# A change to a kernel

A Trainium2 kernel in Tile. Each change is traced through the code before it is run; then its result is given, and at the end why.

## The inputs

From the reference program:

~~~python
kernel_name = 'mk_gnn_resnorm_d2_gnn_r16_6e7d3a'
~~~

The reference program's inputs, by name, type and shape:

~~~text
x: float32 [6250, 256]
src: int32 [100000]
dst: int32 [100000]
edge_attr_64: float32 [100000, 64]
L0_gnn_theta_w: float32 [256, 256]
L0_gnn_theta_b: float32 [256]
L0_gnn_phi_w: float32 [256, 256]
L0_gnn_phi_b: float32 [256]
L1_gnn_W_in: float32 [256, 256]
L1_gnn_b_in: float32 [256]
L1_gnn_W_u0: float32 [320, 256]
L1_gnn_b_u0: float32 [256]
L1_gnn_W_u1: float32 [320, 256]
L1_gnn_b_u1: float32 [256]
L1_gnn_W_ro: float32 [256, 256]
L1_gnn_b_ro: float32 [256]
~~~

## The kernel

This version passes the check below. Parts that the changes do not touch are left out, as marked.

~~~python
from contextlib import ExitStack
import concourse.bass as bass
import concourse.tile as tile
from concourse import mybir
from concourse._compat import with_exitstack
from concourse.ap import dram_disjoint_views
F32 = mybir.dt.float32
BF16 = mybir.dt.bfloat16
I32 = mybir.dt.int32
AF = mybir.ActivationFunctionType
OP = mybir.AluOpType
AX = mybir.AxisListType
PSUM = bass.MemoryType.PSUM
DRAM = bass.MemoryType.DRAM
P = 128
N = 6250
D = 256
DE = 64
E = 100000
NT = 49
K = 8
GE = P * K
NG = -(-E // GE)
EP = NG * GE
STEPS = EP // P
W = DE + 2
PAD = P * NT - 1
BIG = 1.7e38
EPS = 1e-5
BLOCKS = [56] * 12 + [48, 32, 16, 8, 6]
NB = len(BLOCKS)
FS = sum(BLOCKS)
FE = P * FS
FIRST = [sum(BLOCKS[:b]) for b in range(NB)]
PART = 7
ROWS = P * NT
AHEAD = 2 * K
KEPT = 7
SLACK = 600
def span(t):
    def near(n, off):
        p = E * (min(n, N) / N) ** 0.5 + off
        return max(b for b in range(NB) if P * FIRST[b] <= max(p, 0))
    return near(P * t, -SLACK), near(P * (t + 1), SLACK)
SPAN = [span(t) for t in range(NT)]
@with_exitstack
def any_order(
    ctx: ExitStack, tc: tile.TileContext, x, xT, src, dst, he, th_wT, th_b, ph_wT, ph_b,
    w_in, b_in, w_u0, b_u0, w_u1, b_u1, w_ro, b_ro, out,
):
    nc = tc.nc
    const = ctx.enter_context(tc.tile_pool(name="any_const", bufs=1))
    dram = ctx.enter_context(tc.tile_pool(name="any_dram", bufs=1, space=DRAM))
    psum = ctx.enter_context(tc.tile_pool(name="any_psum", bufs=2, space=PSUM))
    jmp = const.tile([P, P], I32)
    nc.gpsimd.iota(jmp, pattern=[[1, P]], base=0, channel_multiplier=-1)
    ident = const.tile([P, P], F32)
    nc.vector.tensor_scalar(ident, jmp, 0.0, None, OP.is_equal)
    below = const.tile([P, P], F32)
    nc.vector.tensor_scalar(below, jmp, 0.0, None, OP.is_lt)
    above = const.tile([P, P], F32)
    nc.vector.tensor_scalar(above, jmp, 0.0, None, OP.is_gt)
    part_i = const.tile([P, 1], I32)
    nc.gpsimd.iota(part_i, pattern=[[0, 1]], base=0, channel_multiplier=1)
    part = const.tile([P, 1], F32)
    nc.vector.tensor_copy(part, part_i)
    col_i = const.tile([P, P], I32)
    nc.gpsimd.iota(col_i, pattern=[[1, P]], base=0, channel_multiplier=0)
    col = const.tile([P, P], BF16)
    nc.vector.tensor_copy(col, col_i)
    ones = const.tile([P, NT], F32)
    nc.vector.memset(ones, 1.0)
    eps = const.tile([P, 1], F32)
    nc.vector.memset(eps, EPS)
    low = const.tile([P, D], F32)
    nc.vector.memset(low, -BIG)
    rows = nc.dram_tensor("any_rows", [EP, W], F32, kind="Internal").ap()
    ways = dram_disjoint_views(rows, K)
    S = dram.tile([EP, D], F32, name="S_any")
    table = [dram.tile([N, D], F32, name=f"any_table{r}") for r in range(3)]
    carry = [dram.tile([P + 1, D], F32, name=f"any_carry{r}") for r in range(3)]
    for r in range(3):
        nc.scalar.dma_start(carry[r][P:P + 1, :], low[0:1, :])
    has = const.tile([P, NT], F32)
    end_i = const.tile([P, NT], I32)
    car_i = const.tile([P, NT], I32)
    lim = const.tile([P, STEPS], F32)
    lim2 = const.tile([P, P], F32)
    order = const.tile([P, STEPS, 2], I32)
    def height(t):
        return min(P, N - t * P)
    def broadcast(v, name):
        t = const.tile([P, D], F32, name=name)
        nc.scalar.dma_start(t, v.partition_broadcast(P))
        return t
    def weight(w, name):
        t = const.tile([P, 2, D], F32, name=name)
        nc.scalar.dma_start(t, w.rearrange("(k p) f -> p k f", p=P))
        return t
    tb = broadcast(th_b, "tb")
    pb = broadcast(ph_b, "pb")
# ... lines 102 to 108 left out
    thph = const.tile([P, 2, 2, D], F32)
# ... lines 110 to 112 left out
    whe = []
    for r, w in enumerate((w_u0, w_u1)):
        t = const.tile([P, 2, D], F32, name=f"whe{r}")
# ... lines 116 to 119 left out
    with tc.tile_pool(name="any_sort1", bufs=1) as one, tc.tile_pool(name="any_sort", bufs=2) as pool:
        full = NG - 1
        rest = (E - full * GE) // K
        d_i = one.tile([P, NG, K], I32)
        s_i = one.tile([P, NG, K], I32)
# ... lines 125 to 129 left out
        d_f = one.tile([P, NG * K], F32)
        nc.vector.tensor_copy(d_f, d_i.rearrange("p g j -> p (g j)"))
        bits = one.tile([P, NG * K], I32)
        lo = one.tile([P, NG * K], BF16)
        hi = one.tile([P, NG * K], BF16)
# ... lines 135 to 138 left out
        def one_hot(g):
            cut = slice(g * K, (g + 1) * K)
            ol = pool.tile([P, K, P], BF16, name="ol")
            nc.vector.tensor_tensor(ol, col.unsqueeze(1).to_broadcast([P, K, P]),
                                    lo[:, cut].unsqueeze(2).to_broadcast([P, K, P]), OP.is_equal)
            oh = pool.tile([P, K, NT], BF16, name="oh")
            nc.vector.tensor_tensor(oh, col[:, :NT].unsqueeze(1).to_broadcast([P, K, NT]),
                                    hi[:, cut].unsqueeze(2).to_broadcast([P, K, NT]), OP.is_equal)
            return ol, oh
        hist = psum.tile([P, 512], F32, tag="a", name="hist")
# ... lines 149 to 153 left out
        cnt = one.tile([P, NT], F32)
        nc.vector.tensor_copy(cnt, hist[:, :NT])
        nc.vector.tensor_scalar(has, cnt, 0.0, None, OP.is_gt)
        incl = one.tile([P, NT], F32)
        nc.vector.tensor_tensor_scan(incl, ones, cnt, 0.0, OP.mult, OP.add)
        before = psum.tile([P, 512], F32, tag="a", name="before")
        nc.tensor.matmul(before[:, :1], above, incl[:, NT - 1:NT], start=True, stop=True)
        base0 = one.tile([P, 1], F32)
        nc.vector.tensor_copy(base0, before[:, :1])
        stop = one.tile([P, NT], F32)
        nc.vector.tensor_scalar(stop, incl, base0, None, OP.add)
        start = one.tile([P, NT], F32)
        nc.vector.tensor_sub(start, stop, cnt)
        end = one.tile([P, NT], F32)
        nc.vector.tensor_scalar(end, stop, -1.0, 0.0, OP.add, OP.max)
        nc.vector.tensor_copy(end_i, end)
        quot_i = one.tile([P, NT], I32)
        nc.vector.tensor_scalar(quot_i, end, 1.0 / STEPS, None, OP.mult)
        owner = one.tile([P, NT], F32)
        nc.vector.tensor_copy(owner, quot_i)
        fix = one.tile([P, NT], F32)
        over = one.tile([P, NT], F32)
# ... lines 176 to 181 left out
        cross = one.tile([P, NT], F32)
        nc.vector.scalar_tensor_tensor(cross, owner, float(STEPS), start, OP.mult, OP.is_gt)
        which = one.tile([P, NT], F32)
        nc.vector.scalar_tensor_tensor(which, owner, -1.0 - P, cross, OP.add, OP.mult)
        nc.vector.tensor_scalar(car_i, which, float(P), None, OP.add)
        T = pool.tile([P, K + 1, NT], F32, name="T")
        nc.vector.tensor_copy(T[:, 0, :], start)
        for g in range(NG):
            n = P if g < full else rest
            row = pool.tile([P, GE], I32, name="row")
# ... lines 192 to 194 left out
            line = pool.tile([P, K, W], F32, name="line", bufs=4)
# ... lines 196 to 202 left out
            row_lo = pool.tile([P, GE], I32, name="row_lo")
            nc.vector.tensor_scalar(row_lo, row, P - 1, None, OP.bitwise_and)
            olT = pool.tile([P, K, P], F32, name="olT")
            nc.vector.tensor_scalar(olT, row_lo.rearrange("p (q j) -> p j q", j=K), part, None, OP.is_equal)
            delta = psum.tile([P, 512], F32, tag="b", name="delta")
# ... lines 208 to 211 left out
            look = psum.tile([P, 512], F32, tag="c", name="look", bufs=4)
            for j in range(K):
                nc.tensor.matmul(look[:, j * NT:(j + 1) * NT], olT[:, j, :], T[:, j, :], start=True, stop=True)
            if g < full:
                T_next = pool.tile([P, K + 1, NT], F32, name="T")
                nc.vector.tensor_copy(T_next[:, 0, :], T[:, K, :])
                T = T_next
            rank = pool.tile([P, K], F32, name="rank")
            same = pool.tile([P, P], F32, name="same")
# ... lines 221 to 224 left out
            pick = pool.tile([P, K, NT], F32, name="pick")
            nc.vector.tensor_tensor(pick, look[:, :K * NT].rearrange("p (j t) -> p j t", j=K), oh, OP.mult)
            base = pool.tile([P, K], F32, name="base")
            nc.vector.tensor_reduce(base, pick, AX.X, OP.add)
            pos = pool.tile([P, K], I32, name="pos", bufs=4)
# ... lines 230 to 236 left out
        keep = one.tile([P, STEPS], F32)
# ... lines 238 to 240 left out
        whole = one.tile([P, 1], F32)
        nc.vector.tensor_reduce(whole, keep, AX.X, OP.min)
        last = one.tile([P, 1], I32)
        nc.vector.memset(last, -1)
        nc.sync.dma_start(last[1:, :], rows_i.rearrange("(p s) w -> p s w", p=P)[:P - 1, STEPS - 1, DE + 1:])
        link = one.tile([P, 1], F32)
# ... lines 247 to 249 left out
        link_p = psum.tile([P, 512], F32, tag="a", name="link_p")
        nc.tensor.transpose(link_p[:, :P], link.to_broadcast([P, P]), ident)
        nc.vector.tensor_copy(lim2, link_p[:, :P])
    node = ctx.enter_context(tc.tile_pool(name="any_node", bufs=1))
    x_sb = node.tile([P, NT, D], F32)
    h_sb = node.tile([P, NT, D], F32)
    early = ctx.enter_context(tc.tile_pool(name="any_early", bufs=1))
    for t in range(NT):
        n = height(t)
        nc.scalar.dma_start(x_sb[:n, t, :], x[t * P:t * P + n, :])
        xt = early.tile([P, 2, P], F32, name="xt", bufs=2)
        nc.scalar.dma_start(xt[:, :, :n], xT.rearrange("(k p) n -> p k n", p=P)[:, :, t * P:t * P + n])
        ps = psum.tile([P, 512], F32, tag="c", name="ps0", bufs=4)
# ... lines 263 to 265 left out
        g0 = early.tile([P, D], F32, name="g", bufs=2)
# ... lines 267 to 269 left out
    work = ctx.enter_context(tc.tile_pool(name="any_work", bufs=2))
    def edges(r):
# ... lines 272 to 274 left out
        for c in range(STEPS // K):
            run = work.tile([P, K, D], F32, name="run", bufs=2)
# ... lines 277 to 281 left out
            if r > 0:
                hr = work.tile([P, K, DE], F32, name="hr", bufs=3)
                nc.scalar.dma_start(hr, R_v[:, c * K:(c + 1) * K, :DE])
                hp = psum.tile([P, 512], F32, tag="a", name="hp")
                for q in range(K // 2):
                    nc.tensor.transpose(hp[:, q * P:(q + 1) * P], hr[:, 2 * q:2 * q + 2, :].rearrange("p s f -> p (s f)"), ident)
                hT = work.tile([P, K // 2, P], F32, name="hT")
                nc.scalar.copy(hT.rearrange("p q e -> p (q e)"), hp)
                for q in range(K // 2):
                    ps = psum.tile([P, 512], F32, tag="c", name="psh", bufs=4)
# ... lines 292 to 302 left out
        lp = psum.tile([P, 512], F32, tag="b", name="lp")
        for k in range(2):
            nc.tensor.transpose(lp[:, k * P:(k + 1) * P], prev[:, k * P:(k + 1) * P], ident)
        cT = work.tile([P, 2, P], F32, name="cT")
        for k in range(2):
            nc.vector.tensor_tensor_scan(cT[:, k, :], lim2, lp[:, k * P:(k + 1) * P], -BIG, OP.min, OP.max)
        cp = psum.tile([P, 512], F32, tag="b", name="cp")
        for k in range(2):
            nc.tensor.transpose(cp[:, k * P:(k + 1) * P], cT[:, k, :], ident)
        cs = work.tile([P, D], F32, name="cs")
        nc.vector.tensor_copy(cs, cp[:, :D])
        nc.sync.dma_start(carry[r][:P, :], cs)
    def best(r, t, n):
        m = work.tile([P, D], F32, name="m", bufs=3)
        nc.gpsimd.indirect_dma_start(out=m[:n], out_offset=None, in_=S,
                                     in_offset=bass.IndirectOffsetOnAxis(ap=end_i[:n, t:t + 1], axis=0))
        v = work.tile([P, D], F32, name="v", bufs=3)
        nc.gpsimd.indirect_dma_start(out=v[:n], out_offset=None, in_=carry[r],
                                     in_offset=bass.IndirectOffsetOnAxis(ap=car_i[:n, t:t + 1], axis=0))
        nc.vector.tensor_max(m[:n], m[:n], v[:n])
        return m
    def norm(dest, a, n):
        st = work.tile([P, nc.vector.BN_STATS_DIM], F32, name="st")
        nc.vector.bn_stats(st[:n], a)
        mv = work.tile([P, nc.vector.BN_AGGR_DIM], F32, name="mv")
        nc.vector.bn_aggr(mv[:n], st[:n])
        sd = work.tile([P, 1], F32, name="sd")
        nc.scalar.activation(sd[:n], mv[:n, 1:2], AF.Sqrt, bias=eps[:n])
        rs = work.tile([P, 1], F32, name="rs")
        nc.vector.reciprocal(rs[:n], sd[:n])
        nc.vector.tensor_scalar(dest, a, mv[:n, 0:1], rs[:n], OP.subtract, OP.mult)
    def project(a, n, w):
        tp = psum.tile([P, 512], F32, tag="b", name="tp")
        for k in range(2):
            nc.tensor.transpose(tp[:, k * P:k * P + n], a[:, k * P:(k + 1) * P], ident[:n, :n])
        aT = work.tile([P, 2, P], F32, name="aT", bufs=3)
        nc.scalar.copy(aT[:, :, :n], tp[:, :2 * P].rearrange("p (k e) -> p k e", k=2)[:, :, :n])
        ps = psum.tile([P, 512], F32, tag="c", name="psp", bufs=4)
        for k in range(2):
            nc.tensor.matmul(ps[:n, :D], aT[:, k, :n], w[:, k, :], start=(k == 0), stop=(k == 1))
        return ps[:n, :D]
    def to_table(r, t, n):
        ps = project(h_sb[:n, t, :], n, wu[r - 1])
        g1 = work.tile([P, D], F32, name="g", bufs=3)
        nc.vector.tensor_add(g1[:n], ps, bu[r - 1][:n])
        nc.scalar.dma_start(table[r][t * P:t * P + n, :], g1[:n])
    edges(0)
    for t in range(NT):
        n = height(t)
        m = best(0, t, n)
        nc.vector.tensor_add(m[:n], m[:n], h_sb[:n, t, :])
        nc.vector.tensor_scalar(m[:n], m[:n], 0.0, has[:n, t:t + 1], OP.max, OP.mult)
        nc.vector.tensor_add(m[:n], m[:n], x_sb[:n, t, :])
        norm(x_sb[:n, t, :], m[:n], n)
        ps = project(x_sb[:n, t, :], n, win_sb)
        nc.vector.tensor_add(h_sb[:n, t, :], ps, bin_sb[:n])
        to_table(1, t, n)
    for r in (1, 2):
        edges(r)
        for t in range(NT):
            n = height(t)
            m = best(r, t, n)
            nc.vector.tensor_scalar(m[:n], m[:n], 0.0, has[:n, t:t + 1], OP.max, OP.mult)
            nc.vector.tensor_add(h_sb[:n, t, :], h_sb[:n, t, :], m[:n])
            if r == 1:
                to_table(2, t, n)
            else:
                ps = project(h_sb[:n, t, :], n, wro_sb)
                o = work.tile([P, D], F32, name="g", bufs=3)
                nc.vector.tensor_add(o[:n], ps, bro[:n])
                nc.vector.scalar_tensor_tensor(o[:n], o[:n], 0.0, x_sb[:n, t, :], OP.max, OP.add)
                y = work.tile([P, D], F32, name="y")
                norm(y[:n], o[:n], n)
                nc.sync.dma_start(out[t * P:t * P + n, :], y[:n])
@with_exitstack
def gnn_kernel(
    ctx: ExitStack, tc: tile.TileContext, x, xT, src, dst, he, th_wT, th_b, ph_wT, ph_b,
    w_in, b_in, w_u0, b_u0, w_u1, b_u1, w_ro, b_ro, pos, heT, xTn, xn, w_inT, out,
):
    nc = tc.nc
    const = ctx.enter_context(tc.tile_pool(name="const", bufs=1))
    dram = ctx.enter_context(tc.tile_pool(name="dram", bufs=1, space=DRAM))
    table = [dram.tile([ROWS, D], F32, name=f"table{r}") for r in range(3)]
    jmp = const.tile([P, P], I32)
    nc.gpsimd.iota(jmp, pattern=[[1, P]], base=0, channel_multiplier=-1)
    ident = const.tile([P, P], F32)
    nc.vector.tensor_scalar(ident, jmp, 0.0, None, OP.is_equal)
    above = const.tile([P, P], F32)
    nc.vector.tensor_scalar(above, jmp, 0.0, None, OP.is_gt)
    every = const.tile([P, P], F32)
    nc.vector.memset(every, 1.0)
    col_i = const.tile([P, P], I32)
    nc.gpsimd.iota(col_i, pattern=[[1, P]], base=0, channel_multiplier=0)
    col = const.tile([P, P], BF16)
    nc.vector.tensor_copy(col, col_i)
    col_f = const.tile([P, P], F32)
    nc.vector.tensor_copy(col_f, col_i)
    floor = const.tile([1, NB], F32)
    nc.vector.memset(floor, 0.0)
    ceil = const.tile([1, NB], F32)
# ... lines 403 to 410 left out
    ends_sb = const.tile([P, 4, NB], I32)
    fd, pd, ld, nd = (ends_sb[:, i, :] for i in range(4))
    s_s = const.tile([P, FS], I32)
    whole = const.tile([P, NB], F32)
    lim = const.tile([P, FS], F32)
    breaks = const.tile([P, 1], I32)
    lo = const.tile([P, FS], BF16)
    hi = const.tile([P, FS], BF16)
    with tc.manual_schedule(), tc.tile_pool(name="pro", bufs=2) as pro, \
            tc.tile_pool(name="pro_ps", bufs=4, space=PSUM) as pps:
        wd = pro.tile([P, 2, D], F32, name="wd", bufs=1)
        wt = pro.tile([P, 2, D], F32, name="wt", bufs=1)
        nc.sync.dma_start(wd, ph_wT.rearrange("(k p) f -> p k f", p=P))
        nc.scalar.dma_start(wt, th_wT.rearrange("(k p) f -> p k f", p=P))
        dp = pro.tile([P, 2 * FS], I32, name="dp", bufs=1)
        d_s, p_s = dp[:, :FS], dp[:, FS:]
        parts = []
        for g in range(NT // PART):
            xg = pro.tile([P, 2, PART * P], F32, name="xg", bufs=NT // PART)
            nc.sync.dma_start(xg, xTn[:, :, g * PART * P:(g + 1) * PART * P])
            parts.append(xg)
            if g == 0:
                nc.sync.dma_start(dp, pos[:, 4 * NB:4 * NB + 2 * FS])
                nc.sync.dma_start(ends_sb.rearrange("p a b -> p (a b)"), pos[:, :4 * NB])
        nc.sync.dma_start(s_s, pos[:, 4 * NB + 2 * FS:])
        nc.vector.tensor_sub(wd, wd, wt)
        def check():
            down = pro.tile([P, FS], F32, name="down", bufs=1)
            nc.vector.tensor_tensor(down, p_s, d_s, OP.is_gt)
            downs = pro.tile([P, 1], F32, name="downs", bufs=1)
            nc.vector.tensor_reduce(downs, down, AX.X, OP.max)
            out_of = pro.tile([1, 2, NB], F32, name="out_of", bufs=1)
            nc.vector.tensor_tensor(out_of[:, 0, :], fd[0:1, :], floor, OP.is_lt)
            nc.vector.tensor_tensor(out_of[:, 1, :], fd[0:1, :], ceil, OP.is_gt)
            bad = pro.tile([1, 1], F32, name="bad", bufs=1)
            nc.vector.tensor_reduce(bad, out_of.rearrange("p a b -> p (a b)"), AX.X, OP.max)
            nc.vector.tensor_max(downs[0:1, :], downs[0:1, :], bad)
            breaks_p = pps.tile([P, 512], F32, name="breaks_p", bufs=1)
            nc.tensor.matmul(breaks_p[:, :1], every, downs, start=True, stop=True)
            nc.vector.tensor_copy(breaks, breaks_p[:, :1])
            keep = pro.tile([P, FS], F32, name="down", bufs=1)
            nc.vector.tensor_tensor(keep, p_s, d_s, OP.is_equal)
            alike = BLOCKS.count(BLOCKS[0])
            nc.vector.tensor_reduce(whole[:, :alike], keep[:, :alike * BLOCKS[0]].rearrange(
                "p (b s) -> p b s", s=BLOCKS[0]), AX.X, OP.min)
            for b in range(alike, NB):
                nc.vector.tensor_reduce(whole[:, b:b + 1], keep[:, FIRST[b]:FIRST[b] + BLOCKS[b]], AX.X, OP.min)
            nc.vector.tensor_scalar(lim, keep, 2.0 * BIG, -BIG, OP.mult, OP.add)
            bits = pro.tile([P, FS], I32, name="bits", bufs=1)
            nc.vector.tensor_scalar(bits, d_s, P - 1, None, OP.bitwise_and)
# ... lines 461 to 463 left out
        for g, xg in enumerate(parts):
            g0 = pro.tile([P, PART, D], F32, name="g0", bufs=3)
            for i in range(0, PART, 2):
                w = min(2, PART - i)
                ps = pps.tile([P, 512], F32, name="ps0")
                for q in range(w):
                    for k in range(2):
                        nc.tensor.matmul(ps[:, q * D:(q + 1) * D], xg[:, k, (i + q) * P:(i + q + 1) * P], wd[:, k, :],
                                         start=(k == 0), stop=(k == 1))
                put = g0[:, i:i + w, :].rearrange("p a f -> p (a f)")
                nc.scalar.copy(put, ps[:, :w * D])
            nc.sync.dma_start(table[0][g * PART * P:(g + 1) * PART * P, :].rearrange("(a p) f -> p a f", p=P), g0)
            if g == 0:
                check()
    bad = nc.values_load(breaks[0:1, 0:1], min_val=0, max_val=P)
    with tc.If(bad > 0) as cmp:
        any_order(tc, x, xT, src, dst, he, th_wT, th_b, ph_wT, ph_b, w_in, b_in, w_u0, b_u0, w_u1, b_u1,
                  w_ro, b_ro, out)
    with cmp.Else():
        in_order(tc, locals())
@with_exitstack
def in_order(ctx: ExitStack, tc: tile.TileContext, g):
    nc = tc.nc
    table, ident, above, every, col, col_f = (g[n] for n in ("table", "ident", "above", "every", "col", "col_f"))
    whole, lim, lo, hi, s_s, fd, pd, ld, nd = (g[n] for n in ("whole", "lim", "lo", "hi", "s_s", "fd", "pd", "ld", "nd"))
    heT, xTn, xn, out = (g[n] for n in ("heT", "xTn", "xn", "out"))
    ctx.enter_context(tc.manual_schedule())
    one = ctx.enter_context(tc.tile_pool(name="one", bufs=1))
    work = ctx.enter_context(tc.tile_pool(name="work", bufs=2))
    psum = ctx.enter_context(tc.tile_pool(name="psum", bufs=2, space=PSUM))
    S = [dram_disjoint_views(nc.dram_tensor(f"S{r}", [FE, D], F32, kind="Internal").ap(), 2) for r in range(3)]
    x_sb = one.tile([P, NT, D], F32, name="x_sb")
    h_sb = one.tile([P, NT, D], F32, name="h_sb")
    has = one.tile([P, NT], F32, name="has")
    end_i = one.tile([P, NT], I32, name="end_i")
    eps = one.tile([P, 1], F32, name="eps")
    nc.vector.memset(eps, EPS)
    ones = one.tile([P, NT], F32, name="ones")
    nc.vector.memset(ones, 1.0)
    def weight(w, name):
        t = one.tile([P, 2, D], F32, name=name)
        nc.scalar.dma_start(t, w.rearrange("(k p) f -> p k f", p=P))
        return t
    def line(v, name):
        t = one.tile([1, D], F32, name=name)
        nc.scalar.dma_start(t, v.rearrange("(o f) -> o f", o=1))
        return t
    th = weight(g["th_wT"], "th")
    tb, pb = line(g["th_b"], "tb"), line(g["ph_b"], "pb")
    wcat = one.tile([P, 2, 2 * D], F32, name="wcat")
    nc.scalar.dma_start(wcat[:, :, :D], g["w_in"].rearrange("(k p) f -> p k f", p=P))
    winT = weight(g["w_inT"], "winT")
    wu0 = weight(g["w_u0"][:D, :], "wu0")
    binT = one.tile([P, 2], F32, name="binT")
    nc.scalar.dma_start(binT, g["b_in"].rearrange("(k p) -> p k", p=P))
    b2 = line(g["b_u0"], "b2")
    wu1 = weight(g["w_u1"][:D, :], "wu1")
    bu1 = line(g["b_u1"], "bu1")
    wro = weight(g["w_ro"], "wro")
    bro = line(g["b_ro"], "bro")
    whe = []
    for r, w in enumerate((g["w_u0"], g["w_u1"])):
        t = one.tile([P, 2, D], F32, name=f"whe{r}")
        nc.vector.memset(t, 0.0)
        for s in range(2):
            nc.scalar.dma_start(t[s * DE:(s + 1) * DE, s, :], w[D:, :])
        whe.append(t)
    link = one.tile([P, NB], F32, name="link")
    nc.vector.tensor_scalar(link, whole, 2.0 * BIG, -BIG, OP.mult, OP.add)
    cs = one.tile([P, KEPT, D + 2], F32, name="cs")
    nc.vector.memset(cs[:, :, D:], 1.0)
    cT = [one.tile([P, 2, P + 1], F32, name=f"cT{i}") for i in range(2)]
    nid = one.tile([P, NB], F32, name="nid")
    def lanes():
        goes = one.tile([P, NB], F32, name="goes")
        nc.vector.tensor_tensor(goes, ld, nd, OP.is_equal)
        nc.vector.tensor_mul(goes, goes, whole)
        nc.vector.tensor_scalar(goes, goes, -1.0, 1.0, OP.mult, OP.add)
        cross = one.tile([P, NB], F32, name="cross")
        nc.vector.tensor_tensor(cross, fd, pd, OP.is_equal)
        nc.vector.tensor_mul(goes, goes, cross)
        nc.vector.scalar_tensor_tensor(nid, fd, 1.0, goes, OP.add, OP.mult)
        nc.vector.tensor_scalar(nid, nid, -1.0, None, OP.add)
    def fuse(i):
        ps = psum.tile([P, 512], F32, tag="pr", name="fuse_p")
        for k in range(2):
            nc.tensor.matmul(ps[:, :D], winT[:, k, i * P:(i + 1) * P], wu0[:, k, :], start=(k == 0), stop=(k == 1))
        nc.scalar.copy(wcat[:, i, D:], ps[:, :D])
    def fuse_b():
        for b, w in ((b2, wu0), (bu1, wu1), (bro, wro)):
            ps = psum.tile([P, 512], F32, tag="pr", name="fuse_p")
            for k in range(2):
                nc.tensor.matmul(ps[:1, :D], binT[:, k:k + 1], w[:, k, :], start=(k == 0), stop=(k == 1))
            nc.vector.tensor_add(b, b, ps[:1, :D])
        nc.vector.tensor_add(tb, tb, pb)
    hist = psum.tile([P, 512], F32, tag="v", name="hist")
    def count(c):
        k = min(K, FS - c * K)
        cut = slice(c * K, c * K + k)
        ol = work.tile([P, K, P], BF16, name="ol", bufs=1)
        nc.vector.tensor_tensor(ol[:, :k, :], col.unsqueeze(1).to_broadcast([P, k, P]),
                                lo[:, cut].unsqueeze(2).to_broadcast([P, k, P]), OP.is_equal)
        oh = work.tile([P, K, NT], BF16, name="oh", bufs=1)
        nc.vector.tensor_tensor(oh[:, :k, :], col[:, :NT].unsqueeze(1).to_broadcast([P, k, NT]),
                                hi[:, cut].unsqueeze(2).to_broadcast([P, k, NT]), OP.is_equal)
        for j in range(k):
            nc.tensor.matmul(hist[:, :NT], ol[:, j, :], oh[:, j, :], start=(c == 0 and j == 0),
                             stop=(c == NG - 1 and j == k - 1))
    cnt, incl, end = (one.tile([P, NT], F32, name=n) for n in ("cnt", "incl", "end"))
    sums = []
    def ends_a():
        nc.vector.tensor_copy(cnt, hist[:, :NT])
        ps = psum.tile([P, 512], F32, tag="pr", name="sums")
        nc.tensor.matmul(ps[:, :NT], above, cnt, start=True, stop=True)
        nc.tensor.matmul(ps[:, 64:64 + NT], every, cnt, start=True, stop=True)
        sums.append(ps)
        nc.vector.tensor_scalar(has, cnt, 0.0, None, OP.is_gt)
    def ends_b():
        lower, total = sums[0][:, :NT], sums[0][:, 64:64 + NT]
        nc.vector.tensor_tensor_scan(incl, ones, total, 0.0, OP.mult, OP.add)
        nc.vector.tensor_sub(end, incl, total)
        nc.vector.tensor_add(end, end, lower)
        nc.vector.tensor_add(end, end, cnt)
        nc.vector.tensor_scalar(end, end, -1.0, 0.0, OP.add, OP.max)
        nc.vector.tensor_copy(end_i, end)
    def stats(a, name):
        st = work.tile([P, nc.vector.BN_STATS_DIM], F32, name="st")
        nc.vector.bn_stats(st, a)
        mv = work.tile([P, nc.vector.BN_AGGR_DIM], F32, name="mv", bufs=4)
        nc.vector.bn_aggr(mv, st)
        sd = work.tile([P, 1], F32, name="sd", bufs=4)
        nc.scalar.activation(sd, mv[:, 1:2], AF.Sqrt, bias=eps)
        return mv, sd
    def norm(dest, a, mv, sd):
        nc.vector.reciprocal(sd, sd)
        nc.vector.tensor_scalar(dest, a, mv[:, 0:1], sd, OP.subtract, OP.mult)
    def turned(a):
        tp = psum.tile([P, 512], F32, tag="tp", name="tp")
        for k in range(2):
            nc.tensor.transpose(tp[:, k * P:(k + 1) * P], a[:, k * P:(k + 1) * P], ident)
        aT = work.tile([P, 2, P], F32, name="aT")
        nc.scalar.copy(aT.rearrange("p k e -> p (k e)"), tp[:, :2 * P])
        return aT
    def times(aT, w, b, n, tag="pr"):
        ps = psum.tile([P, 512], F32, tag=tag, name="prod")
        for k in range(2):
            nc.tensor.matmul(ps[:, :n], aT[:, k, :], w[:, k, :], start=(k == 0), stop=(k == 1 and b is None))
        if b is not None:
            nc.tensor.matmul(ps[:, :n], every[0:1, :], b, start=False, stop=True)
        return ps
    def sweep(r):
        tasks = {}
        def at(slot, f, *a):
            tasks.setdefault(slot, []).append((f, a))
        S_w, S_r = S[r]
        carried_in = []
        pending = []
        def sources(s):
            if s % K == 0:
                runs[s // K] = work.tile([P, K, D], F32, name="run", bufs=4)
            nc.gpsimd.indirect_dma_start(
                out=runs[s // K][:, s % K, :], out_offset=None, in_=table[r],
                in_offset=bass.IndirectOffsetOnAxis(ap=s_s[:, s:s + 1], axis=0))
        def features(c):
            hT[c] = work.tile([P, K // 2, P], F32, name="hT", bufs=4)
            nc.scalar.dma_start(hT[c].rearrange("p q e -> p (q e)"), heT[c])
        def pair(i):
            c, q = divmod(i, K // 2)
            hp[i] = psum.tile([P, 512], F32, tag="he", name="hp")
            nc.tensor.matmul(hp[i], hT[c][:, q, :], whe[r - 1].rearrange("p s f -> p (s f)"), start=True, stop=True)
            if q == K // 2 - 1:
                del hT[c]
        def over_lanes(b, last):
            lp = psum.tile([P, 512], F32, tag="tp", name="lp")
            nc.tensor.transpose(lp[:, 2 * P:3 * P], link[:, b:b + 1].to_broadcast([P, P]), ident)
            lim2 = work.tile([P, P], F32, name="lim2")
            nc.scalar.copy(lim2, lp[:, 2 * P:3 * P])
            for k in range(2):
                nc.tensor.transpose(lp[:, k * P:(k + 1) * P], last[:, k * P:(k + 1) * P], ident)
            to, of = cT[b % 2], cT[(b + 1) % 2]
            def scan():
                for k in range(2):
                    nc.vector.tensor_tensor_scan(to[:, k, 1:], lim2, lp[:, k * P:(k + 1) * P],
                                                 of[:, k, P:] if b else 0.0, OP.min, OP.max)
                if b:
                    nc.scalar.copy(to[:, :, 0:1], of[:, :, P:])
                else:
                    nc.vector.memset(to[:, :, 0:1], 0.0)
            def back():
                cp = psum.tile([P, 512], F32, tag="tp", name="cp")
                for k in range(2):
                    nc.tensor.transpose(cp[:, k * P:(k + 1) * P], to[:, k, :P], ident)
                carried_in.append(b)
                nc.scalar.copy(cs[:, b % KEPT, :D], cp[:, :D])
            at(FIRST[b] + BLOCKS[b], scan)
            at(FIRST[b] + BLOCKS[b] + 1, back)
        def node(t, g, b):
            n = min(P, N - t * P)
            N1 = D + 2 if r == 0 else D
            o = {}
            def rows():
                o["m"] = work.tile([P, D], F32, name="m", bufs=7)
                i = nc.gpsimd.indirect_dma_start(
                    out=o["m"], out_offset=None, in_=S_r[:P * (FIRST[SPAN[t][1]] + BLOCKS[SPAN[t][1]]), :],
                    in_offset=bass.IndirectOffsetOnAxis(ap=end_i[:, t:t + 1], axis=0))
                for w in pending:
                    tc.add_manual_dep(i.ins, w.ins.name, mybir.DependencyInfo(
                        mybir.DependencyClass.Sync, mybir.DependencyReason.DATA), reason="rows of S")
                pending.clear()
            def picks():
                o["pick"] = []
                for blk in range(SPAN[t][0], SPAN[t][1] + 1):
                    p = work.tile([P, P], F32, name="pick", bufs=4)
                    nc.vector.tensor_scalar(p, col_f, nid[:, blk:blk + 1], float(-P * t), OP.subtract, OP.is_equal)
                    o["pick"].append((blk, p))
            def carried():
                assert max(carried_in) - SPAN[t][0] < KEPT
                o["v"] = psum.tile([P, 512], F32, tag="v", name="v")
                for blk, p in o["pick"]:
                    nc.tensor.matmul(o["v"][:, :N1], p, cs[:, blk % KEPT, :N1], start=(blk == SPAN[t][0]),
                                     stop=(blk == SPAN[t][1]))
            def x_in():
                o["xT"] = work.tile([P, 2, P], F32, name="xT", bufs=3)
                nc.sync.dma_start(o["xT"], xTn[:, :, t * P:(t + 1) * P])
            def theta():
                o["h"] = times(o["xT"], th, tb, D, tag="he")
            def theta_out():
                nc.scalar.copy(h_sb[:, t, :], o["h"][:, :D])
            def first_a():
                no = work.tile([P, 1], F32, name="no")
                nc.vector.tensor_scalar(no, o["v"][:, D:D + 1], -1.0, BIG, OP.add, OP.mult)
                nc.vector.scalar_tensor_tensor(o["m"], o["v"][:, :D], no, o["m"], OP.add, OP.max)
            def first_b():
                nc.vector.tensor_add(o["m"], o["m"], h_sb[:, t, :])
                nc.scalar.activation(o["m"], o["m"], AF.Relu, scale=has[:, t:t + 1])
            def first_c():
                nc.vector.tensor_add(o["m"], o["m"], x_sb[:, t, :])
            def first_d():
                o["mv"] = stats(o["m"], "m")
            def first_e():
                norm(x_sb[:, t, :], o["m"], *o["mv"])
                o["aT"] = turned(x_sb[:, t, :])
            def first_f():
                o["g"] = times(o["aT"], wcat[:, :, D:], b2, D)
            def first_g():
                o["ps"] = times(o["aT"], wcat[:, :, :D], None, D)
            def first_h():
                new = work.tile([P, D], F32, name="new", bufs=3)
                nc.scalar.copy(new, o["g"][:, :D])
                nc.scalar.dma_start(table[1][t * P:(t + 1) * P, :], new)
            def first_i():
                nc.scalar.copy(h_sb[:, t, :], o["ps"][:, :D])
            def next_a():
                nc.vector.tensor_max(o["m"], o["m"], o["v"][:, :D])
                nc.scalar.activation(o["m"], o["m"], AF.Relu, scale=has[:, t:t + 1])
            def next_b():
                nc.vector.tensor_add(h_sb[:, t, :], h_sb[:, t, :], o["m"])
                o["aT"] = turned(h_sb[:, t, :])
            def next_c():
                o["ps"] = times(o["aT"], wu1 if r == 1 else wro, bu1 if r == 1 else bro, D)
            def next_d():
                new = work.tile([P, D], F32, name="new", bufs=3)
                nc.scalar.copy(new, o["ps"][:, :D])
                nc.scalar.dma_start(table[2][t * P:(t + 1) * P, :], new)
            def last_d():
                nc.vector.scalar_tensor_tensor(o["m"], o["ps"][:, :D], 0.0, x_sb[:, t, :], OP.max, OP.add)
            def last_e():
                o["mv"] = stats(o["m"], "m")
            def last_f():
                o["y"] = work.tile([P, D], F32, name="new", bufs=3)
                norm(o["y"], o["m"], *o["mv"])
            def last_g():
                nc.scalar.dma_start(out[t * P:t * P + n, :], o["y"][:n])
            at(g, rows)
            if r == 0:
                at(8 * t + 8, x_in)
                at(8 * t + 20, theta)
                at(8 * t + 21, theta_out)
            at(b - 3, picks)
            at(b - 2, carried)
            if r == 0:
                for i, f in ((0, first_a), (1, first_b), (3, first_c), (4, first_d), (6, first_e), (7, first_f),
                             (8, first_g), (9, first_h), (10, first_i)):
                    at(b + i, f)
            else:
                for i, f in ((0, next_a), (2, next_b), (3, next_c)):
                    at(b + i, f)
                for i, f in ((5, next_d),) if r == 1 else ((5, last_d), (6, last_e), (8, last_f), (9, last_g)):
                    at(b + i, f)
        begin = 0
        if r == 0:
            at(8, lanes)
            for i in range(2):
                at(10 + i, fuse, i)
            at(12, fuse_b)
            for i in range(NT // PART):
                at(14 + 8 * i, lambda i=i: nc.sync.dma_start(x_sb[:, i * PART:(i + 1) * PART, :],
                                                             xn[:, i * PART:(i + 1) * PART, :]))
            for c in range(NG):
                at(3 * c + 4, count, c)
            begin = 3 * NG + 6
            at(begin - 2, ends_a)
            at(begin - 1, ends_b)
        gap = (4, 4, 6)[r]
        b = 0
        for t in range(NT):
            e = max(FIRST[SPAN[t][1]] + BLOCKS[SPAN[t][1]], begin)
            b = max(b + (gap if b < FS else 3), e + 4, min(e + AHEAD + 4, FS + 4))
            node(t, max(e, b - AHEAD - 4), b)
        runs, hT, hp = {}, {}, {}
        prev = None
        blk = 0
        for s in range(-AHEAD, FS):
            if s + AHEAD < FS:
                sources(s + AHEAD)
            if s < 0:
                continue
            c, j = divmod(s, K)
            if r > 0:
                if s == 0:
                    for i in range(4):
                        features(i)
                    pair(0)
                elif j == 0 and c + 3 < NG:
                    features(c + 3)
                if s % 2 == 0:
                    if s + 2 < FS:
                        pair(s // 2 + 1)
                    two = runs[c][:, j:j + 2, :].rearrange("p s f -> p (s f)")
                    nc.vector.tensor_add(two, two, hp.pop(s // 2))
            cur = runs[c][:, j, :]
            if s > FIRST[blk]:
                nc.vector.scalar_tensor_tensor(cur, prev, lim[:, s:s + 1], cur, OP.min, OP.max)
            prev = cur
            if j == K - 1 or s in (FS - 3, FS - 1):
                k = 2 if s == FS - 1 else j + 1
                to = S_w[P * FIRST[blk]:P * (FIRST[blk] + BLOCKS[blk]), :].rearrange("(p s) f -> p s f", p=P)
                at_ = s + 1 - k - FIRST[blk]
                pending.append(nc.sync.dma_start(to[:, at_:at_ + k, :], runs[c][:, j + 1 - k:j + 1, :]))
            if s == FIRST[blk] + BLOCKS[blk] - 1:
                over_lanes(blk, prev)
# ... lines 805 to 807 left out
        while tasks:
            for f, a in tasks.pop(min(tasks)):
                f(*a)
    for r in range(3):
        sweep(r)
def kernel(x, src, dst, edge_attr_64, L0_gnn_theta_w, L0_gnn_theta_b, L0_gnn_phi_w, L0_gnn_phi_b,
           L1_gnn_W_in, L1_gnn_b_in, L1_gnn_W_u0, L1_gnn_b_u0, L1_gnn_W_u1, L1_gnn_b_u1,
           L1_gnn_W_ro, L1_gnn_b_ro):
    import numpy as np
    import concourse.bacc as bacc
    from concourse.bass_utils import run_bass_kernel_spmd
    def laid(a, pad, first=None):
        a = np.asarray(a)
        a = np.concatenate([a, np.full((FE - E,) + a.shape[1:], pad, a.dtype)])
        if first is not None:
            a = np.concatenate([np.full(1, first, a.dtype), a[:-1]])
        return [a[P * f:P * (f + n)].reshape((P, n) + a.shape[1:]) for f, n in zip(FIRST, BLOCKS)]
    d, p, s = laid(dst, PAD), laid(dst, PAD, -1), laid(src, 0)
    flat = np.concatenate([b.reshape(-1) for b in d])
    nxt = np.concatenate([flat[1:], np.full(1, -1, flat.dtype)])
    edge = [np.stack([b[:, 0] for b in d], 1), np.stack([b[:, 0] for b in p], 1), np.stack([b[:, -1] for b in d], 1),
            np.stack([nxt[P * f:P * (f + n)].reshape(P, n)[:, -1] for f, n in zip(FIRST, BLOCKS)], 1)]
    pos = np.concatenate(edge + [np.concatenate(a, 1) for a in (d, p, s)], 1).astype(np.int32)
    heT = np.concatenate(laid(edge_attr_64, 0), 1)
    heT = np.pad(heT, ((0, 0), (0, NG * K - FS), (0, 0)))
    heT = heT.reshape(P, NG, K // 2, 2 * DE).transpose(1, 3, 2, 0).reshape(NG, P, K // 2 * P)
    xn = np.concatenate([np.asarray(x), np.zeros((ROWS - N, D), np.float32)])
    given = [
        ("x", x), ("xT", np.asarray(x).T), ("src", src), ("dst", dst), ("he", edge_attr_64),
        ("theta_wT", np.asarray(L0_gnn_theta_w).T), ("theta_b", L0_gnn_theta_b),
        ("phi_wT", np.asarray(L0_gnn_phi_w).T), ("phi_b", L0_gnn_phi_b),
        ("W_in", L1_gnn_W_in), ("b_in", L1_gnn_b_in), ("W_u0", L1_gnn_W_u0), ("b_u0", L1_gnn_b_u0),
        ("W_u1", L1_gnn_W_u1), ("b_u1", L1_gnn_b_u1), ("W_ro", L1_gnn_W_ro), ("b_ro", L1_gnn_b_ro),
        ("pos", pos), ("heT", heT), ("xTn", xn.T.reshape(2, P, ROWS).transpose(1, 0, 2)),
        ("xn", xn.reshape(NT, P, D).transpose(1, 0, 2)), ("W_inT", np.asarray(L1_gnn_W_in).T),
    ]
    nc = bacc.Bacc("TRN2", target_bir_lowering=False, num_devices=1)
    arrays, args = {}, []
    for name, a in given:
        a = np.ascontiguousarray(a)
        arrays[f"in_{name}"] = a
        args.append(nc.dram_tensor(f"in_{name}", a.shape, mybir.dt.from_np(a.dtype), kind="ExternalInput").ap())
    args.append(nc.dram_tensor("out", (N, D), F32, kind="ExternalOutput").ap())
    with tile.TileContext(nc) as tc:
        gnn_kernel(tc, *args)
    r = run_bass_kernel_spmd(nc, [arrays], core_ids=[0])
    return r.results[0]["out"]
~~~

## The check

Each version is built for the chip and then run in the instruction-level simulator with its race detector on. The run must end, and the outputs must be finite and agree with the reference within bounds. A version can fail by a data race, a semaphore race, a deadlock, NaN or inf, wrong values, a read of memory that it has not written, or a refusal by the build. The simulator fills memory that was never written with NaN and refuses most reads of bytes that still belong to an earlier tile. Tile gives a tile its slot at its first write; tiles of one tag take their slots in the order in which the code first writes them, while other ready work may be reordered; a deadlock over slots is found when the kernel is built.

## Change 1, to the kernel above

~~~diff
--- before.py
+++ after.py
@@ -34,8 +34,9 @@
 FIRST = [sum(BLOCKS[:b]) for b in range(NB)]
 PART = 7
 ROWS = P * NT
-AHEAD = 2 * K
-KEPT = 7
+AHEAD = 6 * K
+RING = 10
+KEPT = 8
 SLACK = 600
 def span(t):
     def near(n, off):
@@ -43,6 +44,8 @@
         return max(b for b in range(NB) if P * FIRST[b] <= max(p, 0))
     return near(P * t, -SLACK), near(P * (t + 1), SLACK)
 SPAN = [span(t) for t in range(NT)]
+def gathered(s):
+    return min(FS, s + 1 + AHEAD, FS - (FS - 16 - s) * 5 // 7 if s < FS - 16 else FS)
 @with_exitstack
 def any_order(
     ctx: ExitStack, tc: tile.TileContext, x, xT, src, dst, he, th_wT, th_b, ph_wT, ph_b,
@@ -383,6 +386,7 @@
     const = ctx.enter_context(tc.tile_pool(name="const", bufs=1))
     dram = ctx.enter_context(tc.tile_pool(name="dram", bufs=1, space=DRAM))
     table = [dram.tile([ROWS, D], F32, name=f"table{r}") for r in range(3)]
+    x1 = dram.tile([ROWS, D], F32, name="x1")
     jmp = const.tile([P, P], I32)
     nc.gpsimd.iota(jmp, pattern=[[1, P]], base=0, channel_multiplier=-1)
     ident = const.tile([P, P], F32)
@@ -487,12 +491,12 @@
     table, ident, above, every, col, col_f = (g[n] for n in ("table", "ident", "above", "every", "col", "col_f"))
     whole, lim, lo, hi, s_s, fd, pd, ld, nd = (g[n] for n in ("whole", "lim", "lo", "hi", "s_s", "fd", "pd", "ld", "nd"))
     heT, xTn, xn, out = (g[n] for n in ("heT", "xTn", "xn", "out"))
+    x1 = g["x1"]
     ctx.enter_context(tc.manual_schedule())
     one = ctx.enter_context(tc.tile_pool(name="one", bufs=1))
     work = ctx.enter_context(tc.tile_pool(name="work", bufs=2))
     psum = ctx.enter_context(tc.tile_pool(name="psum", bufs=2, space=PSUM))
     S = [dram_disjoint_views(nc.dram_tensor(f"S{r}", [FE, D], F32, kind="Internal").ap(), 2) for r in range(3)]
-    x_sb = one.tile([P, NT, D], F32, name="x_sb")
     h_sb = one.tile([P, NT, D], F32, name="h_sb")
     has = one.tile([P, NT], F32, name="has")
     end_i = one.tile([P, NT], I32, name="end_i")
@@ -620,7 +624,7 @@
         pending = []
         def sources(s):
             if s % K == 0:
-                runs[s // K] = work.tile([P, K, D], F32, name="run", bufs=4)
+                runs[s // K] = work.tile([P, K, D], F32, name="run", bufs=RING)
             nc.gpsimd.indirect_dma_start(
                 out=runs[s // K][:, s % K, :], out_offset=None, in_=table[r],
                 in_offset=bass.IndirectOffsetOnAxis(ap=s_s[:, s:s + 1], axis=0))
@@ -682,6 +686,9 @@
                 for blk, p in o["pick"]:
                     nc.tensor.matmul(o["v"][:, :N1], p, cs[:, blk % KEPT, :N1], start=(blk == SPAN[t][0]),
                                      stop=(blk == SPAN[t][1]))
+            def x_row():
+                o["x"] = work.tile([P, D], F32, name="x", bufs=3)
+                nc.sync.dma_start(o["x"], xn[:, t, :] if r == 0 else x1[t * P:(t + 1) * P, :])
             def x_in():
                 o["xT"] = work.tile([P, 2, P], F32, name="xT", bufs=3)
                 nc.sync.dma_start(o["xT"], xTn[:, :, t * P:(t + 1) * P])
@@ -697,12 +704,13 @@
                 nc.vector.tensor_add(o["m"], o["m"], h_sb[:, t, :])
                 nc.scalar.activation(o["m"], o["m"], AF.Relu, scale=has[:, t:t + 1])
             def first_c():
-                nc.vector.tensor_add(o["m"], o["m"], x_sb[:, t, :])
+                nc.vector.tensor_add(o["m"], o["m"], o["x"])
             def first_d():
                 o["mv"] = stats(o["m"], "m")
             def first_e():
-                norm(x_sb[:, t, :], o["m"], *o["mv"])
-                o["aT"] = turned(x_sb[:, t, :])
+                norm(o["x"], o["m"], *o["mv"])
+                o["aT"] = turned(o["x"])
+                nc.scalar.dma_start(x1[t * P:(t + 1) * P, :], o["x"])
             def first_f():
                 o["g"] = times(o["aT"], wcat[:, :, D:], b2, D)
             def first_g():
@@ -726,7 +734,7 @@
                 nc.scalar.copy(new, o["ps"][:, :D])
                 nc.scalar.dma_start(table[2][t * P:(t + 1) * P, :], new)
             def last_d():
-                nc.vector.scalar_tensor_tensor(o["m"], o["ps"][:, :D], 0.0, x_sb[:, t, :], OP.max, OP.add)
+                nc.vector.scalar_tensor_tensor(o["m"], o["ps"][:, :D], 0.0, o["x"], OP.max, OP.add)
             def last_e():
                 o["mv"] = stats(o["m"], "m")
             def last_f():
@@ -735,6 +743,8 @@
             def last_g():
                 nc.scalar.dma_start(out[t * P:t * P + n, :], o["y"][:n])
             at(g, rows)
+            if r != 1:
+                at(b - 8, x_row)
             if r == 0:
                 at(8 * t + 8, x_in)
                 at(8 * t + 20, theta)
@@ -756,9 +766,6 @@
             for i in range(2):
                 at(10 + i, fuse, i)
             at(12, fuse_b)
-            for i in range(NT // PART):
-                at(14 + 8 * i, lambda i=i: nc.sync.dma_start(x_sb[:, i * PART:(i + 1) * PART, :],
-                                                             xn[:, i * PART:(i + 1) * PART, :]))
             for c in range(NG):
                 at(3 * c + 4, count, c)
             begin = 3 * NG + 6
@@ -768,16 +775,17 @@
         b = 0
         for t in range(NT):
             e = max(FIRST[SPAN[t][1]] + BLOCKS[SPAN[t][1]], begin)
-            b = max(b + (gap if b < FS else 3), e + 4, min(e + AHEAD + 4, FS + 4))
-            node(t, max(e, b - AHEAD - 4), b)
+            b = max(b + (gap if b < FS else 3), e + 4, gathered(e) + 4)
+            g = e
+            while g < FS and gathered(g + 1) + 4 <= b:
+                g += 1
+            node(t, g, b)
         runs, hT, hp = {}, {}, {}
         prev = None
         blk = 0
-        for s in range(-AHEAD, FS):
-            if s + AHEAD < FS:
-                sources(s + AHEAD)
-            if s < 0:
-                continue
+        for s in range(FS):
+            for i in range(gathered(s - 1) if s else 0, gathered(s)):
+                sources(i)
             c, j = divmod(s, K)
             if r > 0:
                 if s == 0:
~~~

### Trace

1. The diff, hunk by hunk.
 - `AHEAD` 16 → 48, `RING = 10`, `KEPT` 7 → 8; new `gathered(s)`.
 - New DRAM tile `x1` [6272, 256], fetched by `g["x1"]`; `x_sb` is dropped.
 - Tag `run`: bufs 4 → 10.
 - New `x_row`, tag `x`, bufs=3, Sync DMA; `first_c`, `first_e`, `last_d` use `o["x"]`; `first_e` also stores to `x1` from ACT.
 - `at(b - 8, x_row)` when `r != 1`; the bulk `x_sb` loads go.
 - New b and g per node; the gather loop follows `gathered`.

2. `gathered` by hand, FS = 782. s=0: min(782, 49, 235) = 49. s=616: 665. s=672: 782 - 470//7 = 715. s=720: 750. s=764: 781. s≥765: 782. It never decreases and is at least s+1. The ranges `gathered(s-1)..gathered(s)` tile 0..781 once, so each `runs[i // K]` is created before its columns are used. Tile 97 gets columns 0..5; the stores at 779 (k=4) and 781 (k=2) read just those.

3. Run ring. Tile c+10 is first written near s = 8c+32, whereas tile c's last store is issued at 8c+7. At most 7 or 8 tiles are live. Pool's wait is on earlier work.

4. Node slots. A span's top edge in steps is 111.80·sqrt(t+1)+4.69, giving e = 168,168,224,280×3,336×2,392×4,448×3,504×4,560×5,616×5,672×6,720×5,752×4,768×2,776,782×2. In r=0, begin = 300: t0 has b=353, g=300; t5 373/320; t6 389/336; t7 393/340. Later: t15 557/504, t22 625/572, t29 719/672, t36 758/726, t40 776/752, t42 784/763, t43 787/782, t48 802/782. g never precedes e, so all stores for rows below P·e are issued and sit in `pending` or were waited on by an earlier Pool gather.

5. Can tag `m` (7 slots) lock Pool? In r=0 m is last read by `first_e` at b+6. Node t7's gather at slot 340 takes the slot of t0, freed at 359. That release is later in code. Vector must reach 359 with Pool stalled at 340; Pool has already issued sources 0..388 (`gathered(340)` = 389), and rows for t0 and t1 are issued. Vector reaches it, so no cycle. The others: t15/t22 563 against 572, t19/t26 619/624, t24/t31 675/683, t29/t36 725/726, t35/t42 760/763, all in order. t41/t48: 786 against 782, with no source left behind it.

6. Does the manual schedule accept a slot freed later in code? The before version, r=2: t41 has b=778 and `last_f` at 786, while t48's rows sit at 782, eight live m tiles. It builds, so for a slot that another engine frees, only a cross-engine cycle matters.

7. Tag `m`, r=1: released at b+2. t20/t27 619/628, t24/t31 671/683, t29/t36 721/726. t41 frees at 782 and t48 asks at 782; node 41's task is appended first. r=2: released at b+8. t19/t26 621/628, t29/t36 727/731, t33/t40 751/764, then t46..t48 at 782 wait for 787, 793, 796. Vector before those slots needs only rows of nodes up to t43, issued earlier on Pool. Closed.

8. Tag `x`, 3 slots. With gap 4, x_row(t3) lands at b0+4 and needs x(t0), freed by the norm, transposes and ACT store of b0+6. Sync stalls there. What reaches b0+6 through Sync? S stores after b0+4 feed only rows with g' > b0+4, and Pool has already issued sources beyond b0+6 by then. `x_in` for a theta at or before b0+6 was issued 12 slots earlier. With gap 3 the wait is from b0+1 to b0+6; x_row(t43) at 779 waits for `first_e`(t40) at 782, ahead of store 781, and nothing on Vector before it needs that store. In r=2, gap 6: the request is at b0+10 against a release at b0+5; in the gap 3 tail, b0+1 against b0+5. No cycle.

9. Bytes of `x` and `x1`. `xn` is [P, NT, D], so `xn[:, t, :]` is [128, 256], all written. `first_c` reads it, the norm overwrites it in place, PE and the ACT DMA read it; one tracked tile. `x1` rows t·128.. are written in r=0 by ACT DMA, all 49 tiles, and read in r=2 by Sync; a pool tile, so the read waits for the completion semaphore. The Trainium skill, "DMA: Bandwidth & Descriptors", says that full count is what orders them. `locals()` contains `x1`.

10. `cs` ring. `carried` at b-2: r=0 t0 at 351 has blocks up to 5 done (337), SPAN low 0, difference 5 < 8. t42 in r=2 has b=791: block 16 done, low 12, difference 4. The assert holds, and no live block is overwritten.

11. PSUM: four tags by two bufs, 8 banks. `g` lives b+7..b+9, `ps` b+8..b+10, and with gap 3 the next `g` at b+10 follows `first_i` in append order. `v` lives b-2..b. No new overlap.

12. SBUF, bytes per partition, in the Else branch. Visible const, 32-byte padded: 13344. Before: `one` 137088, `work` 62624, total 213056. The Trainium skill's SBUF page puts the usable size at about 208 KiB, 212992. Unpadded the same total is 212220. After: -50176 +49152 +3072 +1024 (cs padded) = +3072, so 216128 padded, or 215300 unpadded. Does it fit?

13. The padded before total is 64 bytes over 212992 and that version builds, so with padding the builder's limit lies above that figure; without padding the new total would exceed it by 2308. Const lines 403 to 410 are not shown. The page says "≈208", and 224 KiB physical is 229376. The printed lines leave this open; it is the main risk.

14. Operands: the `last_d` and `first_c` inputs are SBUF tiles starting at partition 0, as is the PSUM operand; there is one PSUM input, in `last_d`. The ACT store and the Sync loads are plain copies. Legal.

15. Weighing. No cycle, race or stale read was found. The riskiest new access is the m slot of t7 at slot 340, closed by `gathered(340)` = 389, and next the `x1` readback, closed by tile tracking. If the version fails, it would be by space at the build. The forecast is a pass.

Verdict before the run: it passes the check (chance of passing: 70 in 100).

### Result

The version was refused by the build.

~~~text
ValueError: Not enough space for pool "work" with 112.15625 kb per partition, max_allocated=0 in MemoryType.SB. There was 110.9375 kb per partition left
  Pool allocated at kernel.py:497
  line 860, in kernel: gnn_kernel(tc, *args)
~~~

## Trying a fix

Steps 12 and 13 found this fault but left it open. Pool "work" needs 62624 + 49152 + 3072 = 114848 bytes, or 112.15625 kb; 110.9375 kb was left, 1248 bytes short. `RING = 10` set it off. One 8192-byte `run` slot covers the excess, keeping `AHEAD`.

~~~diff
--- before.py
+++ after.py
@@ -36,5 +36,5 @@
 ROWS = P * NT
 AHEAD = 6 * K
-RING = 10
+RING = 9
 KEPT = 8
 SLACK = 600
~~~

Pool "work" falls to 106656 bytes, 104.15625 kb, which leaves 6.78125 kb. Tile c+9 is first written no earlier than s = 8c+24, after tile c's store at 8c+7, and at most 8 tiles are live. Sync may stall in `x_row`, but the sources that Vector needs to release it are already issued. The main risk is a slot deadlock or race that the refusal hid, in tags `x` or `m`. Chance of passing: 80 in 100.

The patched version passed the check.

The pass confirms that `RING = 9` makes pool "work" fit and that no slot deadlock lay behind the refusal; the patched version was not run on a chip. The patch cures the fault, keeps `AHEAD = 6 * K` and gives up one of the six added `run` slots. "Steps 12 and 13 found this fault" is too strong: the growth was right, but step 12 counts `one` 2048 bytes too high.

## Why change 1 failed

All open pools of the Else branch share one SBUF budget: a tag costs its `bufs` times its largest tile, whatever is live. The Trainium skill's SBUF page gives about 208 KiB usable per partition. The visible const tiles take 13344 and `one` takes 85888. With no further const tile, the limit is 212832. The kernel before used 211008, which protected it with 1824 free; the net growth of 3072 exceeded that.

On a chip. The build refuses this version, so no program exists and nothing reaches a chip.

The trace in hindsight. Step 12 went wrong. It put `one` at "137088" before the change, but the printed tiles sum to 135040, so it is 2048 too high. Its work figure, 62624, and the growth, +3072, were right. The correct totals are 211008 before and 214080 after.

Step 13 built on the error. "The padded before total is 64 bytes over 212992 and that version builds" turned a miscount into evidence that the builder's limit lay higher. The before total is in fact 1984 under 212992, and the new one is 1088 over it. Without padding, the step's own 215300 becomes 213252, still 260 over. A passing kernel that appeared to exceed the stated size called for a second sum, with each tile of `one` listed.

Step 15 then forecast a pass although step 13 had named space as the main risk. The unprinted const lines could only add bytes, so they gave no support to a fit. The patched version totals 205888 on the printed lines, and its pass agrees with the corrected sums. It also bears out the conclusion of steps 5 to 8 that no slot wait closes a cycle, with one `run` slot fewer than they assumed.

To carry over. When a change trades one large SBUF tile for deeper rings, list every tile of every open pool, rounded up to 32 bytes, against about 208 KiB. If the passing version then seems to exceed that size, recount before concluding that the limit is higher.
